# Attend phase: the relative-position skew store and band loads are issued from the GpSimd queue instead of the Sync queue

A Trainium2 kernel in raw Bass, reviewed for correctness before it was run.

## The reference

~~~python
import numpy as np
import jax
import jax.numpy as jnp
def _softmax(x, axis=-1):
    return jax.nn.softmax(x, axis=axis)
def _gelu(x):
    return jax.nn.gelu(x, approximate=True)
def _silu(x):
    return jax.nn.silu(x)
def _sigmoid(x):
    return jax.nn.sigmoid(x)
def _layernorm(x, axis=-1, eps=1e-05):
    m = jnp.mean(x, axis=axis, keepdims=True)
    v = jnp.var(x, axis=axis, keepdims=True)
    return (x - m) / jnp.sqrt(v + eps)
def _scatter_add(tgt, idx, src, axis=0):
    return tgt.at[idx].add(src)
def _segment_sum(src, seg, n):
    return jax.ops.segment_sum(src, seg, n)
kernel_name = 'mk_prb_d1_jaxref_r4_4f3c0f'
def setup_inputs(seed: int=0):
    np.random.seed(seed)
    _w = jnp.asarray
    def _L0_attn_setup():
        import jax, jax.numpy as jnp
        import numpy as np
        N_HEADS = 16
        MAX_DIST = 64
        key = jax.random.key(seed)
        ks = jax.random.split(key, 7)
        B, S, D = (16, 128, 256)
        hd = D // N_HEADS
        num_rel = 2 * MAX_DIST + 1
        s = 0.02
        return {'x': jax.random.normal(ks[0], (B, S, D), dtype=jnp.float32), 'Wq': jax.random.normal(ks[1], (D, D), dtype=jnp.float32) * s, 'Wk': jax.random.normal(ks[2], (D, D), dtype=jnp.float32) * s, 'Wv': jax.random.normal(ks[3], (D, D), dtype=jnp.float32) * s, 'Eq': jax.random.normal(ks[4], (num_rel, hd), dtype=jnp.float32) * s, 'Ek': jax.random.normal(ks[5], (num_rel, hd), dtype=jnp.float32) * s, 'Ev': jax.random.normal(ks[6], (num_rel, hd), dtype=jnp.float32) * s}
    _L0_attn_in = _L0_attn_setup()
    def _L0_ffn_setup():
        import jax, jax.numpy as jnp
        import numpy as np
        NUM_EXPERTS = 8
        NUM_SELECTED = 2
        EXPERT_CAPACITY = 128
        NUM_GROUPS = 8
        def _routing(xg, w_router):
            G, T, H = xg.shape
            logits = jnp.einsum('gth,he->gte', xg, w_router)
            probs = jax.nn.softmax(logits, axis=-1)
            _gate, idx = jax.lax.top_k(probs, NUM_SELECTED)
            idx_kt = jnp.swapaxes(idx, 1, 2).reshape(G, -1)
            expert_mask = jax.nn.one_hot(idx_kt, NUM_EXPERTS, dtype=jnp.int32)
            priority = jnp.cumsum(expert_mask, axis=1) * expert_mask - 1
            priority = priority.reshape(G, NUM_SELECTED, T, NUM_EXPERTS)
            priority = jnp.swapaxes(priority, 1, 2).max(axis=2)
            dispatch = jax.nn.one_hot(priority, EXPERT_CAPACITY, dtype=xg.dtype)
            combine = probs[..., None] * dispatch
            return (dispatch, combine)
        key = jax.random.key(seed)
        k1, k2, k3, k4 = jax.random.split(key, 4)
        B, S, H, F = (8, 512, 256, 1024)
        return {'x': jax.random.normal(k1, (B, S, H), jnp.float32), 'w_router': jax.random.normal(k2, (H, NUM_EXPERTS), jnp.float32) * 0.02, 'wi': jax.random.normal(k3, (NUM_EXPERTS, H, F), jnp.float32) * 0.02, 'wo': jax.random.normal(k4, (NUM_EXPERTS, F, H), jnp.float32) * 0.02}
    _L0_ffn_in = _L0_ffn_setup()
    _d = {'L0_attn_x': _L0_attn_in['x'], 'L0_attn_Wq': _L0_attn_in['Wq'], 'L0_attn_Wk': _L0_attn_in['Wk'], 'L0_attn_Wv': _L0_attn_in['Wv'], 'L0_attn_Eq': _L0_attn_in['Eq'], 'L0_attn_Ek': _L0_attn_in['Ek'], 'L0_attn_Ev': _L0_attn_in['Ev'], 'L0_ffn_w_router': _L0_ffn_in['w_router'], 'L0_ffn_wi': _L0_ffn_in['wi'], 'L0_ffn_wo': _L0_ffn_in['wo']}
    _x0 = _d['L0_attn_x']
    _d['L0_attn_x'] = jax.random.normal(jax.random.fold_in(jax.random.key(seed), 1), (8, 1024, 256), dtype=_x0.dtype)
    del _x0
    return _d
def reference(L0_attn_x, L0_attn_Wq, L0_attn_Wk, L0_attn_Wv, L0_attn_Eq, L0_attn_Ek, L0_attn_Ev, L0_ffn_w_router, L0_ffn_wi, L0_ffn_wo):
    def _L0_attn_ref(x, Wq, Wk, Wv, Eq, Ek, Ev):
        import jax, jax.numpy as jnp
        import numpy as np
        N_HEADS = 16
        MAX_DIST = 64
        B, S, D = x.shape
        H = N_HEADS
        hd = D // H
        r = jnp.arange(S)
        rel = jnp.clip(r[:, None] - r[None, :], -MAX_DIST, MAX_DIST) + MAX_DIST
        def proj(W):
            return jnp.einsum('bsd,de->bse', x, W).reshape(B, S, H, hd).transpose(0, 2, 1, 3)
        q, k, v = (proj(Wq), proj(Wk), proj(Wv))
        a_q = Eq[rel]
        a_k = Ek[rel]
        a_v = Ev[rel]
        content = jnp.einsum('bhld,bhmd->bhlm', q, k)
        rel_k = jnp.einsum('bhld,lmd->bhlm', q, a_k)
        rel_q = jnp.einsum('bhmd,lmd->bhlm', k, a_q)
        pos_pos = jnp.einsum('lmd,lmd->lm', a_q, a_k)
        scale = 1.0 / hd ** 0.5
        logits = (content + rel_k + rel_q + pos_pos) * scale
        attn = jax.nn.softmax(logits, axis=-1)
        out = jnp.einsum('bhlm,bhmd->bhld', attn, v) + jnp.einsum('bhlm,lmd->bhld', attn, a_v)
        return out.transpose(0, 2, 1, 3).reshape(B, S, D)
    def _L0_ffn_ref(x, w_router, wi, wo):
        import jax, jax.numpy as jnp
        import numpy as np
        NUM_EXPERTS = 8
        NUM_SELECTED = 2
        EXPERT_CAPACITY = 128
        NUM_GROUPS = 8
        def _routing(xg, w_router):
            G, T, H = xg.shape
            logits = jnp.einsum('gth,he->gte', xg, w_router)
            probs = jax.nn.softmax(logits, axis=-1)
            _gate, idx = jax.lax.top_k(probs, NUM_SELECTED)
            idx_kt = jnp.swapaxes(idx, 1, 2).reshape(G, -1)
            expert_mask = jax.nn.one_hot(idx_kt, NUM_EXPERTS, dtype=jnp.int32)
            priority = jnp.cumsum(expert_mask, axis=1) * expert_mask - 1
            priority = priority.reshape(G, NUM_SELECTED, T, NUM_EXPERTS)
            priority = jnp.swapaxes(priority, 1, 2).max(axis=2)
            dispatch = jax.nn.one_hot(priority, EXPERT_CAPACITY, dtype=xg.dtype)
            combine = probs[..., None] * dispatch
            return (dispatch, combine)
        B, S, H = x.shape
        T = B * S // NUM_GROUPS
        xg = x.reshape(NUM_GROUPS, T, H)
        dispatch, combine = _routing(xg, w_router)
        expert_in = jnp.einsum('gth,gtec->gech', xg, dispatch)
        h = jax.nn.gelu(jnp.einsum('gech,ehf->gecf', expert_in, wi))
        expert_out = jnp.einsum('gecf,efh->gech', h, wo)
        out = jnp.einsum('gech,gtec->gth', expert_out, combine)
        return out.reshape(B, S, H)
    x = L0_attn_x
    xn = _layernorm(x, axis=-1)
    x = x + _L0_attn_ref(xn, L0_attn_Wq, L0_attn_Wk, L0_attn_Wv, L0_attn_Eq, L0_attn_Ek, L0_attn_Ev) + _L0_ffn_ref(xn, L0_ffn_w_router, L0_ffn_wi, L0_ffn_wo)
    return x
_drawn_inputs = setup_inputs
def setup_inputs(seed=0):
    import zlib
    import numpy as np
    out = dict(_drawn_inputs(seed))
    spreads = {}
    factors = {'L0_attn_Wq': 8.0,
     'L0_attn_Wk': 8.0,
     'L0_attn_Wv': 5.299,
     'L0_attn_Eq': 8.0,
     'L0_attn_Ek': 8.0,
     'L0_attn_Ev': 3.396,
     'L0_ffn_w_router': 2.834,
     'L0_ffn_wi': 2.693}
    for name, (base, spread) in spreads.items():
        noise = np.random.default_rng([zlib.crc32(name.encode()), seed]).standard_normal(out[name].shape)
        drawn = base * np.exp(spread * noise) if base else spread * noise
        out[name] = jnp.asarray(drawn.astype(out[name].dtype))
    for name, factor in factors.items():
        out[name] = (out[name] * factor).astype(out[name].dtype)
    return out
~~~

## The kernel before

This version passed the check below.

Parts that the change does not touch are left out, as marked.

~~~python
from contextlib import ExitStack
import concourse.bass as bass
import concourse.mybir as mybir
import numpy as np
F32, BF16 = mybir.dt.float32, mybir.dt.bfloat16
ALU, ACT, AX = mybir.AluOpType, mybir.ActivationFunctionType, mybir.AxisListType
P = 128
B, S, D = 8, 1024, 256
H, HD = 16, 16
NT = S // P
DH = D // P
E, CAP, F = 8, 128, 1024
FT = F // P
MAXD = 64
NH = B * H
GH = 4
NG = NH // GH
SLOTS = 6
KR = SLOTS * HD
QR = KR + 3
VW = HD + 1
QD = 4
CG = P // QD
NQH = NT // QD
WIN = 2 * P
PAD = 64
SCALE = 1.0 / HD ** 0.5
EPS = 1e-5
Q_SLOTS = (0, 0, 0, 1, 1, 2)
K_SLOTS = (2, 0, 1, 0, 1, 0)
# ... lines 31 to 43 left out
def dram(nc, name, shape, dt, kind="Internal"):
    return nc.dram_tensor(name, shape, dt, kind=kind).ap()
# ... lines 46 to 59 left out
def tables_phase(nc, sem, i, scr):
    with ExitStack() as ctx:
        sb = lambda n, s, d=F32: ctx.enter_context(nc.sbuf_tensor(n, s, d))
        NX, NU = P + 1, 3 * P
# ... lines 64 to 81 left out
        pc = ctx.enter_context(nc.psum_tensor("t_pc", [P, 512], F32))
        loaded, zeroed, prod_ready, const_ready = sem("t_loaded"), sem("t_zeroed"), sem("t_prod"), sem("t_const")
        tables_ready, stored = sem("t_ready"), sem("t_stored")
        with nc.Block() as block:
            @block.sync
            def _(sp):
                for dst, src in ((ekx, i["ekx"]), (eqx, i["eqx"]), (equ, i["equ"]), (cols, i["eqk_cols"][0:KR]),
                                 (evx, i["evx"]), (ev128, i["ev_rows"][:, 0, 0:HD]), (ev0, i["ev_rows"][:, 1, 0:HD]),
                                 (marks, i["marks"])):
                    sp.dma_start(dst[:], src).then_inc(loaded, 16)
                sp.wait_ge(zeroed, 1)
                for n in range(4):
                    sp.dma_start(scr.skew[n].rearrange("p t n -> p (t n)"), zero[:]).then_inc(stored, 16)
                sp.wait_ge(tables_ready, 1)
                sp.dma_start(scr.tabq[0:KR, :], outq[:]).then_inc(stored, 16)
# ... lines 97 to 101 left out
            def _(pe):
                pe.wait_ge(prod_ready, 1)
                nc.tensor.matmul(pc[0:1, 0:NX], ones[0:HD, :], prod[0:HD, :], start=True, stop=True).then_inc(const_ready, 1)
            @block.vector
            def _(dve):
# ... lines 107 to 126 left out
                v.tensor_tensor(prod[:, P:NX], negd[:], diff[:, 1:2], ALU.mult).then_inc(prod_ready, 1)
                def split(src, n, marks3, out):
                    dve.drain()
                    v.tensor_copy(hi[:, 0:n], src)
                    dve.drain()
                    v.tensor_tensor(rest[:, 0:n], src, hi[:, 0:n], ALU.subtract)
                    dve.drain()
                    v.tensor_copy(mid[:, 0:n], rest[:, 0:n])
                    dve.drain()
                    v.tensor_tensor(lo[:, 0:n], rest[:, 0:n], mid[:, 0:n], ALU.subtract)
                    v.tensor_scalar(mix[:, 0:n], hi[:, 0:n], marks3[:, 0:1], None, ALU.mult)
                    dve.drain()
                    v.scalar_tensor_tensor(rest[:, 0:n], mid[:, 0:n], marks3[:, 1:2], mix[:, 0:n], ALU.mult, ALU.add)
# ... lines 140 to 155 left out
def tokens_phase(nc, sem, i, scr):
    with ExitStack() as ctx:
        sb = lambda n, s, d=F32: ctx.enter_context(nc.sbuf_tensor(n, s, d))
# ... lines 159 to 184 left out
        ps = [ctx.enter_context(nc.psum_tensor(f"a_ps{n}", [P, 512], F32)) for n in range(8)]
# ... lines 186 to 199 left out
        NL = 14
        units = [(w, op, h) for w, op in ((wq, Q128), (wk, K128)) for h in range(DH)]
        NUN = len(units)
        with nc.Block() as block:
            @block.sync
            def _(sp):
# ... lines 206 to 211 left out
                assert len(loads) == NL
                for dst, src in loads:
                    sp.dma_start(dst, src).then_inc(w_in, 16)
                def load_x(b):
                    for k in range(2):
                        sp.dma_start(xt[:, 4 * k:4 * k + 4, :], i["x"][b, k * S // 2:(k + 1) * S // 2].rearrange(
                            "(t p) d -> p t d", p=P)).then_inc(x_in, 16)
                def body(pair, last):
                    for s in range(2):
# ... lines 221 to 232 left out
                        for u, (_, op, h) in enumerate(units):
                            slots = Q_SLOTS if op == Q128 else K_SLOTS
                            for part, (src, ready) in enumerate(((hi, hi_ready), (mid, mid_ready), (lo, lo_ready))):
                                ge(sp, ready, NUN * b + u + 1)
                                sp.sem_inc(carrier, 1)
                                at = [s for s in range(SLOTS) if slots[s] == part]
                                step = at[1] - at[0] if len(at) > 1 else 1
                                for c in range(2):
                                    dst = scr.opnd[op + c].rearrange("s b e n -> b e s n")[b, h * P:(h + 1) * P]
                                    sp.dma_start(dst[:, at[0]:at[-1] + 1:step, :],
                                                 src[:, u, c:c + 1, :].to_broadcast([P, len(at), S])
                                                 ).then_inc(parts_out[u], 16)
                        ge(sp, in_evac, 4 * (b + 1))
# ... lines 246 to 255 left out
                sp.wait_ge(ein_out, 32 * B)
            @block.tensor
            def _(pe):
                t = nc.tensor
                def transpose_x(b, s):
                    ge(pe, xn_ready, b + 1)
# ... lines 262 to 363 left out
            @block.gpsimd
            def _(pool):
                p = nc.gpsimd
                def body(b):
                    ge(pool, vals_out, 16 * b)
                    for n in range(NT):
                        ge(pool, v_read, NT * b + n + 1)
                        src = vraw[:, n, :].rearrange("p (h d) -> p h d", h=H)
                        for c in range(2):
                            ins = p.tensor_tensor(vb[:, :, n, c, 0:HD], src,
                                                  evrow[:, c, :].rearrange("p (h d) -> p h d", h=H), ALU.add)
                        ins.then_inc(v_evac, 1)
                    for u in range(NUN):
                        ge(pool, hi_ready, NUN * b + u + 1)
                        if u >= 2:
                            ge(pool, lo_ready, NUN * b + u - 1)
                        else:
                            ge(pool, lo_ready, NUN * b)
                        p.tensor_tensor(rest[:, u % 2], proj[:, u % 2], hi[:, u], ALU.subtract).then_inc(rest_ready, 1)
                pool.wait_ge(w_in, 16 * NL)
                pool.wait_ge(vb_cleared, 1)
                turns(pool, B, body)
            @block.vector
            def _(dve):
                v = nc.vector
                row = lambda ap: ap[:].rearrange("p (t a) -> p t a", a=1).to_broadcast([P, NT, E])
                ie = iota_e[:].rearrange("p (t e) -> p t e", e=E)
                def moments(b):
# ... lines 392 to 397 left out
                    dve.drain()
                    v.tensor_scalar(std[:], mv[:, :, 1], EPS, None, ALU.add).then_inc(var_ready, 1)
                def normalize(b, s):
                    ge(dve, std_ready, b + 1)
# ... lines 402 to 408 left out
                def body(pair, last):
                    for s in range(2):
# ... lines 411 to 424 left out
                        for k in range(2):
                            src = prob if k == 0 else left
                            v.tensor_reduce(red[:], src[:], AX.X, ALU.max)
                            dve.drain()
                            v.tensor_tensor(same[:], src[:], row(red), ALU.is_equal)
                            dve.drain()
                            v.scalar_tensor_tensor(cand[:], same[:], -float(E), ie, ALU.mult, ALU.add)
                            dve.drain()
                            v.tensor_reduce(red[:], cand[:], AX.X, ALU.min)
                            dve.drain()
                            v.tensor_scalar(red[:], red[:], float(E), None, ALU.add)
                            dve.drain()
                            v.tensor_tensor(pick[:, k], ie, row(red), ALU.is_equal)
# ... lines 438 to 442 left out
                        def project(u):
                            ge(dve, rest_ready, NUN * b + u - 1 if u >= 2 else NUN * b)
                            op = units[u][1]
                            for half in range(2):
                                ge(dve, pr_done, 2 * (NUN * b + u) + half + 1)
                                for c in range(2):
# ... lines 449 to 451 left out
                                    else:
                                        ins = v.tensor_scalar(dst, pproj[half][:], cols[:, 2 + c:3 + c], None, ALU.add)
                                ins.then_inc(proj_ready, 1)
                        def low(u):
# ... lines 456 to 458 left out
                        def one_hot(n):
# ... lines 460 to 463 left out
                            for e in range(E):
                                ins = v.tensor_scalar(disp[:, n % 2, e * CAP:(e + 1) * CAP], iota_c[:],
                                                      pos[:, n * E + e:n * E + e + 1], None, ALU.is_equal)
                            ins.then_inc(disp_ready, 1)
                        project(0)
# ... lines 469 to 499 left out
def experts_phase(nc, sem, i, scr):
    GC = B * CAP
    with ExitStack() as ctx:
        sb = lambda n, s, d=F32: ctx.enter_context(nc.sbuf_tensor(n, s, d))
# ... lines 504 to 508 left out
        ph = [ctx.enter_context(nc.psum_tensor(f"e_ph{n}", [P, 512], F32)) for n in range(4)]
        po = [ctx.enter_context(nc.psum_tensor(f"e_po{n}", [P, 512], F32)) for n in range(4)]
        e_in = [sem("e_in0"), sem("e_in1")]
        h_done, h_ready, o_done, o_ready, res_out = (sem(f"e_{n}") for n in ("hd", "hr", "od", "or", "ro"))
        UH, UO = 2 * FT, B
        with nc.Block() as block:
            @block.sync
            def _(sp):
# ... lines 517 to 535 left out
                sp.wait_ge(res_out, 16 * E)
            @block.tensor
            def _(pe):
                t = nc.tensor
                def body(pair):
                    for s in range(2):
# ... lines 542 to 578 left out
LE, LT, LU, LP = 1, 3, 6, 7
NR = 4
NP = 2 * QD
ST = GH * NT
NQ = ST // QD
END = ST + LP + 1
QUAD_STEPS = ((0, 1, 2), (3, 4, "far"), (5, 6), (7, "near"))
QL_PER_STEP = 3
QL_STEPS = -(-ST // QL_PER_STEP)
QL_FROM, RQ_FROM = 1, 16
RQ_W = 16
NCH = WIN // RQ_W
def attend_phase(nc, sem, i, scr):
    with ExitStack() as ctx:
        sb = lambda n, s, d=F32: ctx.enter_context(nc.sbuf_tensor(n, s, d))
        k128 = sb("d_k128", [KR, 2, GH, S + 2 * PAD], BF16)
        q128 = sb("d_q128", [QR, 2, GH, S], BF16)
        k0, q0 = sb("d_k0", [KR, 2, S], BF16), sb("d_q0", [KR, 2, S], BF16)
        vals = sb("d_vals", [P, 2, NT, 2, VW])
        band = sb("d_band", [P, 2, GH, NT, WIN])
        qlin = sb("d_qlin", [P, GH, NT, P])
        prob = sb("d_prob", [P, NR, S + 2 * PAD])
        probT = sb("d_probT", [P, NP, NT, P])
# ... lines 602 to 607 left out
        lg = [ctx.enter_context(nc.psum_tensor(f"d_lg{n}", [P, S], F32)) for n in range(2)]
        tp = [ctx.enter_context(nc.psum_tensor(f"d_tp{n}", [P, 512], F32)) for n in range(2)]
        po = ctx.enter_context(nc.psum_tensor("d_po", [P, 512], F32))
        pk = ctx.enter_context(nc.psum_tensor("d_pk", [P, 512], F32))
        ql = pk[:, 0:QL_PER_STEP * (P + 1)].rearrange("p (k x) -> p k x", k=QL_PER_STEP)
        consts, cleared, band_cleared = sem("d_consts"), sem("d_cleared"), sem("d_band_cleared")
        carrier = sem("d_carrier")
        q_in, k_in = [sem(f"d_q_in{n}") for n in range(GH)], sem("d_k_in")
        head_in = [sem(f"d_head_in{n}") for n in range(2)]
        val_in = [sem(f"d_val_in{n}") for n in range(2)]
        ql_done, ql_ready = sem("d_ql_done"), sem("d_ql_ready")
        skew_out = [sem(f"d_skew_out{n}") for n in range(GH)]
        skew_in = sem("d_skew_in")
        rq_done, band_ready = sem("d_rq_done"), sem("d_band_ready")
        lg_done, lg_added, max_ready, prob_ready = (sem(f"d_{n}") for n in ("lgd", "lga", "maxr", "probr"))
        tp_done, tp_read, near_done, near_read = (sem(f"d_{n}") for n in ("tpd", "tpr", "neard", "nearr"))
        win_out = [sem(f"d_win_out{n}") for n in range(NR // 2)]
# ... lines 625 to 632 left out
        def windows(k):
            both = prob[:, k % NR:k % NR + 2, (k % NT) * P:(k % NT) * P + WIN]
            return bass.AP(both.tensor, both.offset, [both.ap[0], [S + 2 * PAD + P, 2], [1, WIN]])
        def ql_tiles(n):
            k = QL_PER_STEP * (n - QL_FROM)
            return range(max(0, k), max(0, min(ST, k + QL_PER_STEP)))
        def opnd_rows(op, g, j):
            return bass.AP(scr.opnd.tensor, op * SLOTS * B * D * S + (GH * g + j) * (HD * S),
                           [[B * D * S, SLOTS], [S, HD], [1, S]])
        def over_groups(eng, main, prefetch):
            for n in range(ST):
                prefetch(0, n, 0)
            def steps(g, par):
                for n in range(ST):
                    main(g, n, par)
                    prefetch(g + 1, n, 1 - par)
            steps(0, 0)
            with eng.Fori(0, (NG - 2) // 2) as pair:
                steps(2 * pair + 1, 1)
                steps(2 * pair + 2, 0)
            for n in range(END):
                main(NG - 1, n, 1)
        def lag(g, n, by):
            k = n - by
            return None if k >= ST or (isinstance(g, int) and g == 0 and k < 0) else k
        with nc.Block() as block:
            @block.sync
            def _(sp):
                def load_group(g, par, n):
                    j = n % GH
                    if n < GH:
                        sp.dma_start(q128[0:KR, par, j, :], opnd_rows(Q128, g, j)).then_inc(q_in[j], 16)
                    else:
                        sp.dma_start(k128[:, par, j, PAD:PAD + S], opnd_rows(K128, g, j)).then_inc(k_in, 16)
                def load_head(g, j, n):
                    dst, op = (q0, Q0) if n == 0 else (k0, K0)
                    sp.dma_start(dst[:, j % 2, :], opnd_rows(op, g, j)).then_inc(head_in[j % 2], 16)
                def load_vals(g, j):
                    sp.dma_start(vals[:, j % 2].rearrange("p t c n -> p (t c n)"),
                                 scr.vals.rearrange("g p t c n -> g p (t c n)")[GH * g + j]).then_inc(val_in[j % 2], 16)
                def prefetch(g, n, par):
                    for j in range(GH):
                        at = QL_FROM - (-NT * (j + 1) // QL_PER_STEP)
                        if n == at:
                            sp.wait_ge(ql_ready, QL_STEPS * g + at - QL_FROM)
                            sp.dma_start(scr.skew[j][:, :, 0:P], qlin[:, j]).then_inc(skew_out[j], 16)
                        if n == at + 1:
                            ge(sp, lg_added, ST * (g - 1))
                            sp.wait_ge(skew_out[j], 16 * (g + 1))
                            for k in range(4):
                                src = bass.AP(scr.skew.tensor, (j * P + 32 * k) * NT * 2 * P,
                                              [[NT * 2 * P - 1, 32], [2 * P, NT], [1, P + 32]])
                                sp.dma_start(band[32 * k:32 * k + 32, par, j, :, 32 * k:32 * k + P + 32],
                                             src).then_inc(skew_in, 16)
                def main(g, n, par):
                    k = lag(g, n, LE + 1)
                    if k is not None and k % 2 == 0:
                        if not (isinstance(g, int) and g == 0 and k < NP):
                            sp.wait_ge(near_in[k // 2 % (NP // 2)], 16 * (ST // NP * g + k // NP))
                            sp.sem_inc(carrier, 1)
                        sp.wait_ge(prob_ready, ST * g + k + 2)
                        sp.dma_start(scr.prow[k % NP:k % NP + 2].rearrange("a p w -> p a w"), windows(k)
                                     ).then_inc(win_out[k // 2 % (NR // 2)], 16)
                    k = lag(g, n, LE + 2)
                    if k is not None and k % 2 == 0:
                        ge(sp, near_done, ST * g + k - NP + 2)
                        sp.sem_inc(carrier, 1)
                        sp.wait_ge(win_out[k // 2 % (NR // 2)], 16 * (ST // NR * g + k // NR + 1))
                        src = bass.AP(scr.prow.tensor, (k % NP) * P * WIN, [[WIN + 1, P], [P * WIN, 2], [1, P]])
                        sp.dma_start(near[:, k % NP:k % NP + 2, :], src).then_inc(near_in[k // 2 % (NP // 2)], 16)
                    k = lag(g, n, LP + 1)
                    if k is not None and k % QD == QD - 1:
                        q = k // QD
                        sp.wait_ge(out_ready, NQ * g + q + 1)
                        sp.sem_inc(carrier, 1)
                        sp.dma_start(scr.attn.rearrange("h q p l -> (h q) p l")[NQ * g + q], out[:, q % 2]
                                     ).then_inc(out_stored[q % 2], 16)
                    if n < 2 * GH and not (isinstance(g, int) and g == NG - 1):
                        if n == 0:
                            ge(sp, lg_done, ST * g)
                            sp.wait_ge(rq_done, NCH * (g + 1))
                            sp.sem_inc(carrier, 1)
                        load_group(g + 1, 1 - par, n)
                    j = n // NT
                    more = n < ST and not (isinstance(g, int) and g == NG - 1 and j == GH - 1)
                    if more and n % NT < 2:
                        ge(sp, lg_done, ST * g + NT * j)
                        load_head(g + (j + 1) // GH, (j + 1) % GH, n % NT)
                    if more and n % NT == LP:
                        ge(sp, pv_done, NQ * g + NQH * j)
                        load_vals(g + (j + 1) // GH, (j + 1) % GH)
                for dst, src in const_loads:
                    sp.dma_start(dst, src).then_inc(consts, 16)
                for n in range(2):
                    load_head(0, 0, n)
                load_vals(0, 0)
                sp.wait_ge(cleared, 1)
                for n in range(2 * GH):
                    load_group(0, 0, n)
                sp.wait_ge(band_cleared, 2)
                over_groups(sp, main, prefetch)
                for k in range(2):
                    sp.wait_ge(out_stored[k], 16 * NG * NQ // 2)
            @block.tensor
            def _(pe):
                t = nc.tensor
                def prefetch(g, n, par):
                    tiles = ql_tiles(n)
                    k = n - RQ_FROM
                    if tiles or 0 <= k < NCH:
                        ge(pe, ql_ready, QL_STEPS * g + min(n - QL_FROM, QL_STEPS))
                        ge(pe, band_ready, NCH * g + max(0, k))
                    if k == 0:
                        pe.wait_ge(k_in, 16 * GH * (g + 1))
                    for q in tiles:
                        if q % NT == 0:
                            pe.wait_ge(q_in[q // NT], 16 * (g + 1))
                        last = t.matmul(ql[:, q % QL_PER_STEP, :], q128[:, par, q // NT, (q % NT) * P:(q % NT + 1) * P], tabq[:],
                                        start=True, stop=True)
                    if tiles:
                        last.then_inc(ql_done, 1)
                    if 0 <= k < NCH:
                        for a in range(RQ_W):
                            w = RQ_W * k + a
                            keys = k128[:, par].rearrange("k h (t c) -> k h t c", c=P)[:, :, w // P:w // P + NT, w % P]
                            last = t.matmul(pk[:, a * GH * NT:(a + 1) * GH * NT], tabk[:, w // P, WIN - w:WIN - w + P], keys,
                                            start=True, stop=True)
                        last.then_inc(rq_done, 1)
                def main(g, n, par):
                    if n < ST:
                        j, row = n // NT, n % NT
                        if row == 0:
                            pe.wait_ge(head_in[j % 2], 32 * (2 * g + j // 2 + 1))
                        ge(pe, prob_ready, ST * g + n - 1)
                        split = row * P + PAD
                        for a, z in ((0, min(split, 512)), (512, split), (split, 512), (max(split, 512), S)):
                            if z > a:
                                base0 = a >= split
                                q = q0[:, j % 2, :] if base0 else q128[0:KR, par, j, :]
                                keys = k0[:, j % 2, a:z] if base0 else k128[:, par, j, PAD + a:PAD + z]
                                last = t.matmul(lg[n % 2][:, a:z], q[:, row * P:(row + 1) * P], keys, start=True, stop=True)
                        last.then_inc(lg_done, 1)
                    k = lag(g, n, LT)
                    if k is not None:
                        pe.wait_ge(prob_ready, ST * g + k + 1)
                        for half in range(2):
# ... lines 779 to 785 left out
                    k = lag(g, n, LP)
                    if k is not None:
                        q, at = k // QD, k % QD
                        hd = q // NQH
                        if at == 0:
                            ge(pe, out_ready, NQ * g + q)
                            if q % NQH == 0:
                                pe.wait_ge(val_in[hd % 2], 16 * (2 * g + hd // 2 + 1))
                            pe.wait_ge(tp_read, 2 * (ST * g + QD * (q + 1)))
                        for what in QUAD_STEPS[at]:
                            if what == "far":
                                pe.wait_ge(far_ready, ST * g + QD * (q + 1))
                            if what == "near":
                                pe.wait_ge(near_read, ST * g + QD * (q + 1))
                            for c in range(QD):
# ... lines 801 to 808 left out
                                last = t.matmul(po[CG * c:CG * c + VW, 0:P], table, probs,
                                                start=what == 0, stop=what == "near")
                        if at == QD - 1:
                            last.then_inc(pv_done, 1)
                    k = lag(g, n, LU)
                    if k is not None:
                        pe.wait_ge(near_in[k // 2 % (NP // 2)], 16 * (ST // NP * g + k // NP + 1))
                        pe.wait_ge(tp_read, 2 * (ST * g + min(n - LT, ST - 1)) + 1)
# ... lines 817 to 820 left out
                pe.wait_ge(cleared, 1)
                over_groups(pe, main, prefetch)
            @block.scalar
            def _(act):
                a = nc.scalar
                def main(g, n, par):
                    k = lag(g, n, LE)
                    if k is not None:
                        ge(act, tp_done, 2 * (ST * g + k - NR + 1))
                        ge(act, win_out[k // 2 % (NR // 2)], 16 * (ST // NR * g + k // NR))
                        act.wait_ge(max_ready, ST * g + k + 1)
                        a.activation(prob[:, k % NR, PAD:PAD + S], lg[k % 2][:], ACT.Exp,
                                     bias=nmax[:, k % NR:k % NR + 1]).then_inc(prob_ready, 1)
                    k = lag(g, n, LT)
                    if k is not None:
                        ge(act, pv_done, NQ * g + k // QD - 1)
                        for half in range(2):
                            act.wait_ge(tp_done, 2 * (ST * g + k) + half + 1)
                            a.copy(probT[:, k % NP, 4 * half:4 * half + 4, :].rearrange("p a c -> p (a c)"),
                                   tp[half][:]).then_inc(tp_read, 1)
                    k = lag(g, n, LU)
                    if k is not None:
                        act.wait_ge(near_done, ST * g + k + 1)
                        a.copy(nearT[:, k % NP, :], tp[0][:, 0:P]).then_inc(near_read, 1)
                    k = lag(g, n, LP)
                    if k is not None and k % QD == QD - 1:
                        q = k // QD
                        ge(act, out_stored[q % 2], 16 * (NQ // 2 * g + q // 2))
                        act.wait_ge(pv_done, NQ * g + q + 1)
                        a.copy(out[:, q % 2], po[:, 0:P]).then_inc(out_ready, 1)
                act.wait_ge(cleared, 1)
                over_groups(act, main, lambda g, n, par: None)
            @block.gpsimd
            def _(pool):
                p = nc.gpsimd
                def main(g, n, par):
                    k = lag(g, n, LT)
                    if k is not None:
                        row, slot = k % NT, k % NP
                        ge(pool, pv_done, NQ * g + k // QD - 1)
                        pool.wait_ge(tp_read, 2 * (ST * g + k + 1))
                        if row == 0:
                            p.tensor_tensor(far[:, slot, :], probT[:, slot, 0, :], fmask[:, 1, :], ALU.mult).then_inc(far_ready, 1)
                        else:
                            ge(pool, far_ready, ST * g + k)
                            p.tensor_tensor(farm[:], probT[:, slot, row - 1:row + 1, :], fmask[:], ALU.mult)
                            pool.drain()
                            p.tensor_tensor(far[:, slot, :], farm[:, 0, :], farm[:, 1, :], ALU.add).then_inc(far_ready, 1)
                p.memset(band[:, 1], 0.0).then_inc(band_cleared, 1)
                pool.wait_ge(consts, 16 * len(const_loads))
                over_groups(pool, main, lambda g, n, par: None)
            @block.vector
            def _(dve):
                v = nc.vector
                def prefetch(g, n, par):
                    tiles = ql_tiles(n)
                    if tiles:
                        dve.wait_ge(ql_done, QL_STEPS * g + n - QL_FROM + 1)
                    for q in tiles:
                        j, row = q // NT, q % NT
                        if row == 0:
                            ge(dve, skew_out[j], 16 * g)
                        ins = v.scalar_tensor_tensor(qlin[:, j, row, :], qmask[:], ql[:, q % QL_PER_STEP, P:P + 1],
                                                     ql[:, q % QL_PER_STEP, 0:P], ALU.mult, ALU.add)
                    if tiles:
                        ins.then_inc(ql_ready, 1)
                    k = n - RQ_FROM
                    if 0 <= k < NCH:
                        if k == 0:
                            dve.wait_ge(skew_in, 16 * 4 * GH * (g + 1))
                        dve.wait_ge(rq_done, NCH * g + k + 1)
                        dst = band[:, par].rearrange("p h t w -> p (h t) w")[:, :, RQ_W * k:RQ_W * (k + 1)]
                        v.tensor_tensor(dst, pk[:].rearrange("p (w n) -> p n w", w=RQ_W), dst, ALU.add).then_inc(band_ready, 1)
                def main(g, n, par):
                    if n < ST:
                        if n == 0:
                            dve.wait_ge(band_ready, NCH * (g + 1))
                        a, z, at = window(n % NT)
                        dve.wait_ge(lg_done, ST * g + n + 1)
                        v.tensor_tensor(lg[n % 2][:, a:z], lg[n % 2][:, a:z],
                                        band[:, par, n // NT, n % NT, at:at + z - a], ALU.add).then_inc(lg_added, 1)
                        dve.wait_ge(lg_added, ST * g + n + 1)
                        v.tensor_reduce(nmax[:, n % NR:n % NR + 1], lg[n % 2][:], AX.X, ALU.max, negate=True).then_inc(max_ready, 1)
                for edge in (slice(0, PAD), slice(PAD + S, 2 * PAD + S)):
                    v.memset(k128[:, :, :, edge], 0.0)
                    v.memset(prob[:, :, edge], 0.0)
                v.memset(q128[KR:QR], 1.0)
                v.memset(po[:], 0.0)
                dve.drain()
                dve.sem_inc(cleared, 1)
                v.memset(band[:, 0], 0.0).then_inc(band_cleared, 1)
                dve.wait_ge(consts, 16 * len(const_loads))
                over_groups(dve, main, prefetch)
def combine_phase(nc, sem, i, scr, y):
    with ExitStack() as ctx:
        sb = lambda n, s, d=F32: ctx.enter_context(nc.sbuf_tensor(n, s, d))
        eo, xt = (sb(f"c_{n}", [P, 2, NT * D]) for n in ("eo", "x"))
        at = sb("c_at", [P, 2, H, NQH, P])
        rz = sb("c_rz", [P, 2, QD, QD])
        pos, prob = sb("c_pos", [P, 2, NT * E]), sb("c_prob", [P, 2, NT * E])
# ... lines 921 to 923 left out
        tp = [ctx.enter_context(nc.psum_tensor(f"c_tp{n}", [P, 512], F32)) for n in range(4)]
        po = [ctx.enter_context(nc.psum_tensor(f"c_po{n}", [P, 512], F32)) for n in range(2)]
        pa = [ctx.enter_context(nc.psum_tensor(f"c_pa{n}", [P, 512], F32)) for n in range(2)]
        consts = sem("c_consts")
        NA = H // QD * NQH
# ... lines 929 to 934 left out
        with nc.Block() as block:
            @block.sync
            def _(sp):
                def load_experts(b, s):
                    for dst, src in ((eo, scr.eout.rearrange("b c e d -> b c (e d)")), (pos, scr.pos), (prob, scr.prob)):
                        sp.dma_start(dst[:, s], src[b]).then_inc(b_in[s], 16)
                def load_attention(b, s):
                    for k in range(4):
                        sp.dma_start(at[:, s, k * H // 4:(k + 1) * H // 4].rearrange("p h q l -> p (h q) l"),
                                     scr.attn.rearrange("(b k h) q p l -> b k p (h q) l", b=B, k=4)[b, k]).then_inc(a_in[s], 16)
                    for k in range(2):
                        sp.dma_start(xt[:, s, k * NT * D // 2:(k + 1) * NT * D // 2].rearrange("p (t d) -> p t d", d=D),
                                     i["x"].rearrange("b (k t p) d -> b k p t d", k=2, p=P)[b, k]).then_inc(a_in[s], 16)
                def body(pair, last):
                    for s in range(2):
# ... lines 950 to 957 left out
                        if not last:
                            load_experts(b + 2, s)
                for dst, src in ((iota_c[:], i["iota_c"]), (ident[:], i["ident"])):
                    sp.dma_start(dst, src).then_inc(consts, 16)
                for s in range(2):
                    load_attention(s, s)
                    load_experts(s, s)
                batch_pairs(sp, body)
                sp.wait_ge(stored, 16 * B)
            @block.tensor
            def _(pe):
                t = nc.tensor
                def attention(b, s, u):
                    ge(pe, at_read, NA * b + u - 1)
                    for h in range(QD):
                        last = t.transpose(pa[u % 2][:, h * P:(h + 1) * P], at[:, s, QD * (u // NQH) + h, u % NQH, :], ident[:])
                    last.then_inc(at_done, 1)
                def turn(b, n):
# ... lines 976 to 1019 left out
            @block.gpsimd
            def _(pool):
                def body(pair, last):
                    for s in range(2):
                        b = 2 * pair + s
                        ge(pool, a_in[s], 96 * (pair + 1))
                        ge(pool, at_read, NA * (b + 1))
                        sums = base[:, s].rearrange("p t d -> p (t d)")
                        nc.gpsimd.tensor_tensor(sums, sums, xt[:, s], ALU.add).then_inc(base_ready, 1)
                batch_pairs(pool, body)
            @block.vector
            def _(dve):
# ... lines 1032 to 1073 left out
def build(nc, ins, y, upto=5):
    with ExitStack() as ctx:
        sem = lambda name: ctx.enter_context(nc.semaphore(name))
# ... lines 1077 to 1085 left out
def layouts(x, Wq, Wk, Wv, Eq, Ek, Ev, wr, wi, wo):
    f = lambda a: np.ascontiguousarray(np.asarray(a))
    Eq, Ek, Ev = f(Eq), f(Ek), f(Ev)
    N = 2 * MAXD
    rev = N - np.arange(P + 1)
    clipped = np.clip(np.arange(3 * P) - P, 0, N)
    head_rows = lambda a: np.tile(a, H)
    marks = np.zeros((KR, 6), np.float32)
    for r in range(KR):
        marks[r, Q_SLOTS[r // HD]] = 1
        marks[r, 3 + K_SLOTS[r // HD]] = 1
    p, c = np.arange(P)[:, None], np.arange(P)[None, :]
    fmask = np.stack([c + MAXD > p, c - MAXD > p], 1).astype(np.float32)
    return {
        "x": f(x), "wq": f(Wq), "wk": f(Wk), "wv": f(Wv), "wr": f(wr), "wi": f(wi), "wo": f(wo),
        "ekx": f(np.tile(Ek[rev].T, (SLOTS, 1))), "eqx": f(np.tile(Eq[rev].T, (SLOTS, 1))),
        "equ": f(np.tile(Eq[clipped].T, (SLOTS, 1))),
        "eqk_cols": f(np.stack([np.tile(a, P // HD) for a in (Eq[N], Eq[0], Ek[N], Ek[0])], 1)),
        "evx": f(Ev[rev[:P]]),
        "ev_rows": f(np.broadcast_to(np.stack([head_rows(Ev[N]), head_rows(Ev[0])])[None], (P, 2, D))),
        "marks": marks,
        "ident": np.eye(P, dtype=np.float32),
        "iota_c": f(np.broadcast_to(np.arange(CAP, dtype=np.float32), (P, CAP))),
        "iota_e": f(np.broadcast_to(np.tile(np.arange(E, dtype=np.float32), NT), (P, NT * E))),
# ... lines 1110 to 1113 left out
def program(arrays, nc, upto=5):
    ins = {n: nc.dram_tensor(f"in_{n}", a.shape, mybir.dt.from_np(a.dtype), kind="ExternalInput").ap()
           for n, a in arrays.items()}
    y = nc.dram_tensor("out_y", (B, S, D), F32, kind="ExternalOutput").ap()
# ... lines 1118 to 1129 left out
~~~

## The change

The attend phase turns the query-side relative scores into a diagonal band by storing `qlin` to `scr.skew` in DRAM and reading it back with a row step one element short. This change takes those stores and loads out of the Sync stream, which also carries the probability windows, operand loads and output stores, and gives them to GpSimd. GpSimd already walks the same `over_groups` schedule, so the transfers keep their step numbers, waits and semaphores. The `band_cleared` wait moves with them, since only the band loads need it.

~~~diff
--- before.py
+++ after.py
@@ -669,22 +669,8 @@
                     sp.dma_start(dst[:, j % 2, :], opnd_rows(op, g, j)).then_inc(head_in[j % 2], 16)
                 def load_vals(g, j):
                     sp.dma_start(vals[:, j % 2].rearrange("p t c n -> p (t c n)"),
                                  scr.vals.rearrange("g p t c n -> g p (t c n)")[GH * g + j]).then_inc(val_in[j % 2], 16)
-                def prefetch(g, n, par):
-                    for j in range(GH):
-                        at = QL_FROM - (-NT * (j + 1) // QL_PER_STEP)
-                        if n == at:
-                            sp.wait_ge(ql_ready, QL_STEPS * g + at - QL_FROM)
-                            sp.dma_start(scr.skew[j][:, :, 0:P], qlin[:, j]).then_inc(skew_out[j], 16)
-                        if n == at + 1:
-                            ge(sp, lg_added, ST * (g - 1))
-                            sp.wait_ge(skew_out[j], 16 * (g + 1))
-                            for k in range(4):
-                                src = bass.AP(scr.skew.tensor, (j * P + 32 * k) * NT * 2 * P,
-                                              [[NT * 2 * P - 1, 32], [2 * P, NT], [1, P + 32]])
-                                sp.dma_start(band[32 * k:32 * k + 32, par, j, :, 32 * k:32 * k + P + 32],
-                                             src).then_inc(skew_in, 16)
                 def main(g, n, par):
                     k = lag(g, n, LE + 1)
                     if k is not None and k % 2 == 0:
                         if not (isinstance(g, int) and g == 0 and k < NP):
@@ -728,10 +714,9 @@
                 load_vals(0, 0)
                 sp.wait_ge(cleared, 1)
                 for n in range(2 * GH):
                     load_group(0, 0, n)
-                sp.wait_ge(band_cleared, 2)
-                over_groups(sp, main, prefetch)
+                over_groups(sp, main, lambda g, n, par: None)
                 for k in range(2):
                     sp.wait_ge(out_stored[k], 16 * NG * NQ // 2)
             @block.tensor
             def _(pe):
@@ -865,11 +850,26 @@
                             ge(pool, far_ready, ST * g + k)
                             p.tensor_tensor(farm[:], probT[:, slot, row - 1:row + 1, :], fmask[:], ALU.mult)
                             pool.drain()
                             p.tensor_tensor(far[:, slot, :], farm[:, 0, :], farm[:, 1, :], ALU.add).then_inc(far_ready, 1)
+                def prefetch(g, n, par):
+                    for j in range(GH):
+                        at = QL_FROM - (-NT * (j + 1) // QL_PER_STEP)
+                        if n == at:
+                            pool.wait_ge(ql_ready, QL_STEPS * g + at - QL_FROM)
+                            pool.dma_start(scr.skew[j][:, :, 0:P], qlin[:, j]).then_inc(skew_out[j], 16)
+                        if n == at + 1:
+                            ge(pool, lg_added, ST * (g - 1))
+                            pool.wait_ge(skew_out[j], 16 * (g + 1))
+                            for k in range(4):
+                                src = bass.AP(scr.skew.tensor, (j * P + 32 * k) * NT * 2 * P,
+                                              [[NT * 2 * P - 1, 32], [2 * P, NT], [1, P + 32]])
+                                pool.dma_start(band[32 * k:32 * k + 32, par, j, :, 32 * k:32 * k + P + 32],
+                                             src).then_inc(skew_in, 16)
                 p.memset(band[:, 1], 0.0).then_inc(band_cleared, 1)
+                pool.wait_ge(band_cleared, 2)
                 pool.wait_ge(consts, 16 * len(const_loads))
-                over_groups(pool, main, lambda g, n, par: None)
+                over_groups(pool, main, prefetch)
             @block.vector
             def _(dve):
                 v = nc.vector
                 def prefetch(g, n, par):
~~~

## The check

The check is the build for the chip, then a run in the instruction-level simulator with its race detector on. The run must end, and the outputs must be finite and agree with the reference within bounds. The ways it can end:

A. it passes
B. a data race: two accesses to the same memory (SBUF, PSUM or DRAM) that nothing orders, a PSUM bank conflict among them
C. a semaphore race: a wait that different increments can meet, or an increment or clear that is not ordered with a wait and can change what the wait sees
D. deadlock or hang: instructions wait on each other for ever, whether the build finds the cycle, the simulator stops, or the run times out
E. NaN or inf turns up in an output or on the way
F. wrong values: finite, but they differ from the reference by more than the check allows
G. a read of memory that was never written or still holds another tile's data, or an access out of bounds
H. the build refuses the kernel: no space, an operand or instruction that the hardware rules do not allow, or a check of the builder such as low-precision accumulation
I. the chip stops the program with an error

## The review, before the run

**Deadlock, the main new risk.** GpSimd now interleaves `main(g, n)` with `prefetch(g + 1, n)`.
- `at = QL_FROM - (-NT * (j + 1) // QL_PER_STEP)` gives 4, 7, 9, 12. Stores go out at those steps and loads at 5, 8, 10, 13.
- DVE needs all 16 loads at n = 16 (`skew_in, 16 * 4 * GH * (g + 1)`).
- Before its last loads, GpSimd passes `main(g, 13)`. That needs `tp_read` for tile 10 and `pv_done` ≥ 8g+1. Quad 0 closes at PE step 10, and the maximum for tile 10 is DVE step 10.
- The wait at `n == at` asks for `ql_ready` 11g+at-1, which DVE produces at step at-1.
- In the other direction, PE needs `far_ready` for quad q at step 4q+8. GpSimd computes its last tile at step 4q+6.
- Every wait points to the same step or an earlier one, and every wait for GpSimd's work to an earlier one, so the move closes no cycle.

**Start.** GpSimd runs all of `prefetch(0, …)` first, on `ql_ready` and `skew_out` only. SP enters `main(0, 0)` and stops at `rq_done` ≥ 16. That count needs `q_in` and `k_in`, which SP issued earlier, and band loads, which GpSimd now issues independently. `band_cleared` gets one increment from GpSimd's memset and one from DVE's, and neither is behind GpSimd's wait for 2.

**`band`.**
- The memset of half 1 is on GpSimd. `pool.wait_ge(band_cleared, 2)` waits for its completion before any band DMA. Half 0 is covered by the same wait.
- DVE reaches the data through `skew_in`.
- Reuse by group g follows the reads of group g-2 through `lg_added` ≥ 32(g-1). The `ql_ready` wait implies this too, since DVE produces it after those reads.

**`qlin` and `scr.skew`.**
- Store after write: `ql_ready`. Overwrite of `qlin` after store: DVE's `ge(dve, skew_out[j], 16 * g)`.
- Load after store: `pool.wait_ge(skew_out[j], 16 * (g + 1))`. This wait matters because a store and the load that reads it back are not ordered by the queue they share.
- Next store after the old loads: DVE passes the `skew_in` wait of group g before any `ql_ready` of group g+1.

**Semaphore counts.**
- `skew_out[j]` gains 16 per group. DVE's wait on the old value precedes the `ql_ready` that releases the next store.
- `skew_in` gains 256 per group. The next group's increments come after DVE's wait.
- Prefetch covers group 0, group 1 in `steps(0, 0)`, and 2 to 31 from 15 loop trips. The tail has none.

**What SP lost.** Its remaining transfers could have leaned on the removed waits, so each was checked.
- `load_group`: `lg_done` 32g and `rq_done` 16(g+1), then `carrier`. This covers buffer reuse and the `q_in` and `k_in` counts.
- `load_head`: `lg_done` 32g+8j retires head j-1, the last user of that slot.
- `load_vals`: `pv_done` 8g+2j does the same.
- Windows: `near_in` and `prob_ready`. Near loads: `near_done` and `win_out`. Output: `out_ready`.
- `cleared` is still waited for on SP. None of these needs `ql_ready`, `lg_added`, `skew_out` or `band_cleared`.

**Legality on the GpSimd queue.** The Trainium skill's DMA page makes transpose HWDGE-only; these are plain copies. The same `qlin`, `scr.skew` and `band` operands already went through HWDGE, which cannot cast. A store is 1024 runs of 512 bytes, about 64 per engine. Four loads are 256 runs of 640 bytes each. Addresses are static; only the waits depend on `g`, as GpSimd's earlier waits already did. DVE port contention can delay descriptors but does not block them for ever.

**Unchanged and safe.** The diagonal source stays inside head j's rows, and its off-range columns fall in the zeroed half. PSUM use, shapes and arithmetic are unchanged. `farm` and `far` keep their waits and drain. Outstanding transfers end before the block does, since DVE consumes all of `skew_in`.

**Least trust:** the two back-to-back waits before the four band loads, which have no `carrier` increment where SP's other sites have one. The identical sequence passed on SP, and the first wait is redundant.

A 0.89, B 0.03, C 0.02, D 0.03, E 0.003, F 0.007, G 0.005, H 0.012, I 0.003

Forecast: A.

## The result

The version passed the check.

## Which parts matter

Each of these was run through the same check:

- the change without its part at lines 673 to 686 (from `def prefetch(g, n, par):`) of the kernel before: passed the check
- the change without its part at lines 869 to 871 (from `p.memset(band[:, 1], 0.0).then_inc(band_cleared, 1)`) of the kernel before: deadlocked ("DeadlockException: Deadlock detected! / simulate(): machine quiescent with 46 timeline(s) still parked — deadlock: /   core 0 I-11625: parked on SemWait { wait: SyncWait { sync_type: semaphore, id: 173, ant_name: Some("d_maxr"), wait_mode: sem_ge_imm, wait_value: Some(1), wait_reg: None }, receive_overhead_ns: 8 }")

## Why

The change moves one producer, the skew stores and band loads, into another engine's instruction stream. It passed as a whole. It depends on at least three things: someone still issues the transfers, GpSimd reaches them in time, and every wait that ordered them came along.

**Someone issues them.** `over_groups(pool, main, prefetch)` is now the only caller.
- Without the part at lines 869 to 871, the run deadlocked with a timeline parked on `d_maxr` at value 1. The printed code has one wait on `max_ready`, ScalarE's `act.wait_ge(max_ready, ST * g + k + 1)`, and it asks for 1 only at g = 0, k = 0. That is `main(0, 1)`, since `LE` is 1.
- VectorE runs all of `prefetch(0, n, 0)` before `main(0, 0)`, where `max_ready` first rises. At n = 16 it waits for `skew_in` ≥ 16 * 4 * 4 = 256, which nothing increments in that version.
- ScalarE therefore waits for VectorE, and VectorE for transfers that no engine issues. The message prints only the first of these; the second is read from the code.
- With the old Sync-side `def prefetch` left in, the check passed. Sync passes an empty lambda, so that definition is dead code.

**In time.** Stores fall at steps 4, 7, 9 and 12, loads at 5, 8, 10 and 13, and VectorE needs all 16 loads at step 16.
- `main(g, 13)` on GpSimd precedes the last loads in code order and waits for tile 10's `tp_read`. In its own step 13, ScalarE first does the Exp of tile 12, which needs VectorE's `main(g, 12)`. That comes before VectorE's wait at step 16.
- In the other direction, PE needs quad q's `far_ready` at step 4q + 8, and GpSimd reaches the quad's last tile at step 4q + 6.
- Loads placed more than four steps later would put GpSimd's last load behind a ScalarE Exp whose maximum VectorE produces only after its wait at step 16, which could close a cycle (not run).

**Waits that came along.**
- Zeroing before load: `pool.wait_ge(band_cleared, 2)` covers GpSimd's memset of half 1 and VectorE's of half 0.
- Store before load: `pool.wait_ge(skew_out[j], 16 * (g + 1))`. The Trainium skill's page on DMA says a shared queue does not order two DMAs, so this wait is needed on GpSimd as on Sync. Without it the load could read old rows of `scr.skew` (not run).
- `qlin` reuse: VectorE's `ge(dve, skew_out[j], 16 * g)`, unchanged.
- `band` reuse: VectorE finishes group g-2's adds before it produces group g's `ql_ready`, and the store waits for that. `ge(pool, lg_added, ST * (g - 1))` repeats it.

**What Sync lost.** Its remaining transfers carry their own waits. For example, `load_group` waits for `lg_done` and `rq_done`, and the first group's loads follow `sp.wait_ge(cleared, 1)`.

**Not settled.** No run removes a single wait, so which are strictly needed rests on reading. The body of `ge` and some attend lines are left out above. What the `carrier` increments on Sync are for, and why the moved pair of waits does without one, is not shown; the same pair without it passed on both engines. No timing is shown, so whether the move is faster is open.

## On a chip

On GpSimd these transfers use software descriptor generation, which the Trainium skill's page on SBUF says stalls while VectorE holds the shared port pair in a 2-port mode, so their timing on a chip is open. The skill's hang notes also name too many descriptors on the Pool queue as a cause of hangs; the code gives about 1024 runs per store and 256 per load, and nothing shown tells whether that queue takes them comfortably.

## The review in hindsight

The forecast was right. The deciding step was laying the moved steps (4 to 13) against VectorE's need at step 16 and against GpSimd's own waits in `main`, together with the check that Sync's remaining transfers do not lean on the removed waits. The run without the GpSimd call parks in the chain that follows from VectorE's `skew_in` wait, which the review had named.

One real flaw is that the deadlock chain was cut short. "the maximum for tile 10 is DVE step 10" overlooks that ScalarE, in code order, does the Exp of tile 12 before it copies tile 10 in the same step. The true dependency is VectorE's step 12. That still lies before step 16, so the conclusion stands, but the margin is smaller than the text suggests.

## What to carry to other kernels

When DMA issue moves from one engine's stream to another, check that exactly one engine still calls it: a definition left behind uncalled is harmless, while a missing call parks the consumers that wait for the transfer, and the parked wait reported may be several links away. Interleave the moved waits with the new engine's own waits step by step, in code order, and compare with the step at which the consumer first needs the data. Carry over each completion wait, including the one between a store and the load that reads it back, because a shared DMA queue does not order the two.
